# A change to a kernel

A Trainium2 kernel in raw Bass. Each change is traced through the code before it is run; then its result is given, and at the end why.

## The inputs

From the reference program:

~~~python
kernel_name = 'mk_vit_tower_cls_d2_tok_img512_r4_6244b1'
~~~

The reference program's inputs, by name, type and shape:

~~~text
x: float32 [32, 3, 64, 64]
cls_tok: float32 [1, 1, 128]
L0_tok_W: float32 [128, 768]
L0_tok_b: float32 [128]
L0_attn_wq: complex64 [8, 16, 16]
L0_attn_wk: complex64 [8, 16, 16]
L0_attn_wv: complex64 [8, 16, 16]
L0_attn_w1: complex64 [128, 128]
L0_attn_w2: complex64 [128, 128]
L0_attn_gn_scale: float32 [128]
L0_attn_gn_bias: float32 [128]
L0_ffn_gate_w: float32 [8, 128]
L0_ffn_gate_b: float32 [8]
L0_ffn_sw1: float32 [2, 512, 128]
L0_ffn_sb1: float32 [2, 512]
L0_ffn_sw2: float32 [2, 128, 512]
L0_ffn_sb2: float32 [2, 128]
L0_ffn_rw1: float32 [8, 512, 128]
L0_ffn_rb1: float32 [8, 512]
L0_ffn_rw2: float32 [8, 128, 512]
L0_ffn_rb2: float32 [8, 128]
L1_attn_w_qkv: float32 [128, 1536]
L1_attn_b_qkv: float32 [1536]
L1_attn_th1: float32 [8, 8]
L1_attn_th2: float32 [8, 8]
L1_attn_w_out: float32 [512, 128]
L1_attn_b_out: float32 [128]
L1_ffn_Wg: float32 [128, 32]
L1_ffn_W1: float32 [32, 128, 128]
L1_ffn_b1: float32 [32, 128]
L1_ffn_W2: float32 [32, 128, 128]
L1_ffn_b2: float32 [32, 128]
~~~

## The kernel

This version passes the check below. Parts that the changes do not touch are left out, as marked.

~~~python
from contextlib import ExitStack
import numpy as np
import concourse.bass as bass
from concourse import mybir
F32 = mybir.dt.float32
I32 = mybir.dt.int32
U32 = mybir.dt.uint32
F32R = mybir.dt.float32r
BF16 = mybir.dt.bfloat16
ALU = mybir.AluOpType
ACT = mybir.ActivationFunctionType
AX = mybir.AxisListType
B, S, D = 32, 17, 128
T = B * S
IMGS = 7
GT = IMGS * S
G = -(-T // GT)
# ... lines 18 to 26 left out
EM = 32
CAP = int(np.ceil(1.25 * 2 * T / EM))
SLOTS = CAP + CAP % 2
CHUNK = 8
QS = EM // CHUNK
CW = CHUNK * SLOTS
# ... lines 33 to 42 stand in the diff
def cols(g):
    return slice(g * GT, g * GT + rows(g))
def build(nc, dram, out):
    with ExitStack() as ctx:
        def sb(name, shape, dt=F32):
            return ctx.enter_context(nc.sbuf_tensor(name, shape, dt))
        def sb_in(scope, name, shape, dt=F32):
            return scope.enter_context(nc.sbuf_tensor(name, shape, dt))
        def sem(name):
            return ctx.enter_context(nc.semaphore(name))
        ps = ctx.enter_context(nc.psum_tensor("ps", [128, 8, 512], F32))
# ... lines 54 to 56 left out
        iota = sb("iota", [GT, EM])
# ... lines 58 to 75 left out
        router_w = sb("router_w", [128, EM])
        before = sb("before", [GT, GT], BF16)
# ... lines 78 to 80 left out
        pair_sel = sb("pair_sel", [EM, EM // 2, PAIR], BF16)
        own_row = sb("own_row", [2 * CHUNK, CHUNK])
        ones_r = sb("ones_r", [2 * CHUNK, 128], F32R)
        moe_b1 = sb("moe_b1", [128, EM])
        moe_b2 = sb("moe_b2", [EM, D])
        h = sb("h", [GT, G, D])
        xn = sb("xn", [GT, G, D])
        xT = sb("xT", [128, T])
# ... lines 89 to 91 left out
        probs = sb("probs", [GT, G, EM])
        picked = sb("picked", [GT, G, EM], BF16)
        second = sb("second", [GT, G, EM])
        top8 = sb("top8", [GT, G, 8])
        top_i = sb("top_i", [GT, G, 8], U32)
        top_f = sb("top_f", [GT, G, 8])
        r_max = sb("r_max", [GT, G])
        r_sum = sb("r_sum", [GT, G])
        weight = sb("weight", [GT, G, EM])
        w_rows = sb("w_rows", [GT, G, WR], F32R)
        w_rowsT = sb("w_rowsT", [WR, T], F32R)
        weightT = sb("weightT", [EM, T])
# ... lines 104 to 114 left out
        slots = sb("slots", [GT, G, EM])
# ... lines 116 to 122 left out
        slotT = sb("slotT", [EM, T], BF16)
        x_hi = sb("x_hi", [GT, G, D], F32R)
        x_lo = sb("x_lo", [GT, G, D], F32R)
# ... lines 126 to 192 left out
        xn_ready = sem("xn_ready")
# ... lines 194 to 198 left out
        xT_ready = sem("xT_ready")
# ... lines 200 to 223 left out
        logits_done = sem("logits_done")
        shifted = sem("shifted")
        exp_ready = sem("exp_ready")
        weight_ready = sem("weight_ready")
        w_turned = sem("w_turned")
        wT_ready = sem("wT_ready")
# ... lines 230 to 262 left out
        attn_turned = sem("attn_turned")
        attnT_ready = sem("attnT_ready")
        pv_done = sem("pv_done")
        ao_ready = sem("ao_ready")
        proj1_done = sem("proj1_done")
# ... lines 268 to 276 stand in the diff
        buf_ready = sem("buf_ready")
        wrow_done = sem("wrow_done")
        wrow_ready = sem("wrow_ready")
        wcast_done = sem("wcast_done")
        mup_done = sem("mup_done")
# ... lines 282 to 294 left out
        def here(eng, *names):
            for n in names:
                eng.wait_ge(loaded[n], 16)
# ... lines 298 to 300 left out
        def _(sp):
# ... lines 302 to 320 left out
            load("iota", iota[:], dram["iota"])
# ... lines 322 to 331 left out
            load("router_w", router_w[:], dram["router_w"])
# ... lines 333 to 345 left out
            sp.wait_ge(xn_ready, 2 * G + 1)
# ... lines 347 to 353 left out
        def _(pool):
            def load(name, dst, src):
                pool.dma_start(dst, src).then_inc(loaded[name], 16)
            nc.gpsimd.memset(h[:, G - 1, :], 0.0)
            nc.gpsimd.memset(sq[:, :, :, E16:E16 + 1], EPS)
# ... lines 359 to 364 stand in the diff
            nc.gpsimd.memset(w_rows[:].bitcast(F32), 1.0).then_inc(zeroed, 1)
            load("embed_rows", embed_rows[:], dram["embed_rows"])
            load("embed_ind", embed_ind[:], dram["embed_ind"])
            load("sign", sign[:], dram["sign"])
            load("gn_scale", gn_scale[:], dram["gn_scale"].partition_broadcast(GT))
            load("gn_bias", gn_bias[:], dram["gn_bias"].partition_broadcast(GT))
            def rstd(nth, groups=range(G)):
                for g in groups:
                    pool.wait_ge(var_ready, nth * G + g + 1)
# ... lines 374 to 378 left out
            load("before", before[:], dram["before"])
            load("ones", ones[:], dram["ones"])
            def split_w1(e, slot, w_use, reuse):
# ... lines 382 to 384 left out
                nc.gpsimd.tensor_tensor(w1_hi[slot][:], w1_slot[slot][:], one[:].to_broadcast([128, FF]),
                                        ALU.mult).then_inc(w1_hi_ready, 1)
                pool.wait_ge(w1_hi_ready, e + 1)
                nc.gpsimd.tensor_tensor(w1_lo[slot][:], w1_slot[slot][:], w1_hi[slot][:].bitcast(F32),
                                        ALU.subtract).then_inc(w1_split, 1)
            def split_w2(e, slot, w_use, spent):
# ... lines 391 to 393 left out
                nc.gpsimd.tensor_tensor(w2_hi[slot][:], w2_slot[slot][:],
                                        one[:].unsqueeze(2).to_broadcast([128, FC, D]), ALU.mult).then_inc(w2_hi_ready, 1)
                pool.wait_ge(w2_hi_ready, e + 1)
                nc.gpsimd.tensor_tensor(w2_lo[slot][:], w2_slot[slot][:], w2_hi[slot][:].bitcast(F32),
                                        ALU.subtract).then_inc(w2_split, 1)
            def gates(g):
# ... lines 400 to 402 left out
                nc.gpsimd.tensor_tensor(gate[0:n, g, :], gate_t[0:n, g, :], swish, ALU.mult).then_inc(gate_step, 1)
                pool.wait_ge(gate_step, 2 * g + 1)
                nc.gpsimd.tensor_tensor(gate[0:n, g, :], gate[0:n, g, :], swish, ALU.add).then_inc(gate_step, 1)
                pool.wait_ge(gate_step, 2 * g + 2)
                nc.gpsimd.tensor_tensor(gate_s[0:n, g, :], gate[0:n, g, :], gn_scale[0:n, :],
                                        ALU.mult).then_inc(gates_ready, 1)
                nc.gpsimd.tensor_tensor(gate_o[0:n, g, :], gate[0:n, g, :], gn_bias[0:n, :],
                                        ALU.mult).then_inc(gates_ready, 1)
            def head_rstd(g):
                n = rows(g)
                pool.wait_ge(gvar_ready, g + 1)
                own = slice(g * H, (g + 1) * H)
                nc.gpsimd.tensor_tensor(gn_rstd[0:n, own], gn_var[0:n, own], minus_half[0:n].to_broadcast([n, H]),
                                        ALU.pow).then_inc(grstd_ready, 1)
            split_w1(0, 0, 16, False)
            here(pool, "own_sel")
            nc.gpsimd.tensor_copy(pick_row[:], own_sel[:].unsqueeze(2).to_broadcast([WR, ER, 128])
                                  ).then_inc(pick_ready, 1)
            here(pool, "gn_scale", "gn_bias")
            nc.gpsimd.tensor_scalar(gn_scale[:], gn_scale[:], 0.5, None, ALU.mult).then_inc(gn_halved, 1)
            nc.gpsimd.tensor_scalar(gn_bias[:], gn_bias[:], 0.5, None, ALU.mult).then_inc(gn_halved, 1)
# ... lines 424 to 439 left out
            for p in range(2):
                pool.wait_ge(hid_hi_ready, p + 1)
                nc.gpsimd.tensor_tensor(hid_lo[:, 0, 2 * p:2 * p + 2, :], hid[:, 0, 2 * p:2 * p + 2, :],
                                        hid_hi[:, 0, 2 * p:2 * p + 2, :].bitcast(F32),
                                        ALU.subtract).then_inc(hid_lo0_ready, 1)
# ... lines 445 to 453 left out
            here(pool, "th1", "th2", "sel_m")
            nc.gpsimd.tensor_tensor(mix_w[:].rearrange("p h g m -> p (h g) m"),
                                    th1[:].unsqueeze(2).to_broadcast([GT, H * H, S]),
                                    sel_m[:].unsqueeze(1).to_broadcast([GT, H * H, S]),
                                    ALU.mult).then_inc(mixw_ready, 1)
            nc.gpsimd.tensor_tensor(mix2_w[:].rearrange("p c h m -> p (c h) m"),
                                    th2[:].rearrange("p c h -> p (c h)").unsqueeze(2).to_broadcast([HC * S, 2 * H, S]),
                                    sel_m[0:HC * S].unsqueeze(1).to_broadcast([HC * S, 2 * H, S]),
# ... lines 462 to 472 stand in the diff
                for g in groups:
                    act.wait_ge(xn_turned, layer * G + g + 1)
                    nc.scalar.copy(xT[:, cols(g)], ps[:, TURN_BANK[layer] + g % 2, 0:rows(g)]).then_inc(xT_ready, 1)
            turn_out(0)
            here(act, "sign")
            for u in (0, 2, 4):
                act.wait_ge(proj_done, u + 1)
                src = ps[:, 0:2, 0:HALF]
                if u == 0:
                    last = nc.scalar.copy(halves(kT[:, 0, :]), src)
# ... lines 483 to 487 left out
            def values_out0(g):
                n = rows(g)
                act.wait_ge(vg_done, g + 1)
                nc.scalar.copy(vg[0:n, g, :], ps[0:n, VG_BANKS[g], 0:3 * D]).then_inc(vg_out, 1)
                nc.scalar.activation(gate_t[0:n, g, :], ps[0:n, VG_BANKS[g], 2 * D:3 * D], ACT.Tanh,
                                     scale=0.5).then_inc(tanh_ready, 1)
            def heads_out(g):
# ... lines 495 to 497 left out
                nc.scalar.copy(yT_raw[:, g % 2, :, 0:rows(g)],
# ... lines 499 to 505 left out
            def z_out(g):
                act.wait_ge(z_turned, g + 1)
                nc.scalar.copy(zT[:, cols(g)], ps[:, 6, 0:rows(g)]).then_inc(zT_ready, 1)
# ... lines 509 to 511 left out
            for i in range(1, G + 6):
# ... lines 513 to 520 left out
                if 0 <= i - 6 < G:
                    turn_out(1, range(i - 6, i - 5))
            act.wait_ge(shifted, 1)
            nc.scalar.activation(probs[:, :, 0:ER], probs[:, :, 0:ER], ACT.Exp).then_inc(exp_ready, 1)
            def gelus(e, parity, split=None, spent=None):
                for c in range(FC):
# ... lines 527 to 531 left out
                    if c % 2:
# ... lines 533 to 535 left out
                        nc.scalar.copy(hid_hi[:, parity, c - 1:c + 1, :],
                                       hid[:, parity, c - 1:c + 1, :]).then_inc(hid_hi_ready, 1)
            here(act, "b1_cols")
# ... lines 539 to 545 left out
            turn_out(2)
            here(act, "b_qk")
# ... lines 548 to 552 left out
            for i in range(G + 2):
                if 0 <= i - 1 < G:
                    g = i - 1
                    act.wait_ge(p_turned, g + 1)
                    nc.scalar.copy(pT[:, g % 2, :, 0:rows(g)],
# ... lines 558 to 562 left out
                    nc.scalar.activation(sm_e[0:n, i % 2], sm_e[0:n, i % 2], ACT.Exp).then_inc(sme_ready, 1)
                if 0 <= i - 2 < G:
                    g = i - 2
                    n = rows(g)
                    for p in range(2):
                        act.wait_ge(attn_turned, 2 * g + p + 1)
# ... lines 569 to 583 stand in the diff
                nc.scalar.copy(slotT[:, cols(g)], ps[0:EM, 3 + g % 4, 0:rows(g)]).then_inc(wT_ready, 1)
            def gathered(q):
                act.wait_ge(gather_done, q + 1)
                nc.scalar.copy(buf[:, q % 2, 0:CW], ps[:, 0, 0:CW]).then_inc(buf_ready, 1)
            gathered(0)
            for g in range(G):
                act.wait_ge(w_turned, 2 * G + g + 1)
                nc.scalar.copy(weightT[0:EM, cols(g)], ps[0:EM, 3 + g % 4, 0:rows(g)]).then_inc(wT_ready, 1)
            here(act, "moe_b1")
            for q in range(QS):
# ... lines 594 to 605 left out
                nc.scalar.copy(o_hi[:, q], ps[0:PAIR, 3, :]).then_inc(mout_hi, 1)
            act.wait_ge(combined, QS)
            nc.scalar.copy(halves(yT[:]), ps[:, 6:8, 0:HALF]).then_inc(yT_ready, 1)
        @blk.vector
        def _(dve):
            steps = [0]
            def step(ins):
                steps[0] += 1
                ins.then_inc(dve_step, 1)
                dve.wait_ge(dve_step, steps[0])
            def stats(nth, g):
                dve.wait_ge(h_joined, nth * G + g + 1)
                nc.vector.bn_stats(bn[:, g, :], h[:, g, :]).then_inc(stats_ready, 1)
            def aggregate(nth, g):
                dve.wait_ge(stats_ready, nth * G + g + 1)
                nc.vector.bn_aggr(mv[:, g, :], bn[:, g, :]).then_inc(aggr_ready, 1)
            def variance(nth, g):
                dve.wait_ge(aggr_ready, nth * G + g + 1)
                nc.vector.tensor_scalar(ln_var[:, g:g + 1], mv[:, g, 1:2], EPS, None,
                                        ALU.add).then_inc(var_ready, 1)
            def normalise(nth, g):
                dve.wait_ge(rstd_ready, nth * G + g + 1)
                nc.vector.tensor_scalar(xn[:, g, :], h[:, g, :], mv[:, g, 0:1], ln_rstd[:, g:g + 1],
                                        ALU.subtract, ALU.mult).then_inc(xn_ready, 1)
            def layernorm(nth, join):
                for t in range(G + 4):
                    if t < G:
                        join(t).then_inc(h_joined, 1)
                    for late, piece in ((1, stats), (2, aggregate), (3, variance), (4, normalise)):
                        if 0 <= t - late < G:
                            piece(nth, t - late)
            def top2(n_experts, nth):
                p = probs[:, :, 0:n_experts]
                shape = [GT, G, n_experts]
                step(nc.vector.tensor_reduce(r_max[:], p, AX.X, ALU.max))
                nc.vector.tensor_tensor(p, p, r_max[:].unsqueeze(2).to_broadcast(shape),
                                        ALU.subtract).then_inc(shifted, 1)
                dve.wait_ge(exp_ready, nth)
                step(nc.vector.tensor_reduce(r_sum[:], p, AX.X, ALU.add))
                step(nc.vector.reciprocal(r_sum[:], r_sum[:]))
                step(nc.vector.tensor_tensor(p, p, r_sum[:].unsqueeze(2).to_broadcast(shape), ALU.mult))
                for g in range(G):
                    last = nc.vector.max(top8[:, g, :], probs[:, g, 0:n_experts])
                step(last)
                for g in range(G):
                    last = nc.vector.max_index(top_i[:, g, :], top8[:, g, :], probs[:, g, 0:n_experts])
                step(last)
                step(nc.vector.tensor_copy(top_f[:], top_i[:]))
                numbers = iota[:, 0:n_experts].unsqueeze(1).to_broadcast(shape)
                nc.vector.tensor_tensor(picked[:, :, 0:n_experts], numbers,
# ... lines 656 to 668 stand in the diff
                dve.wait_ge(embed_done, g + 1)
                return nc.vector.tensor_copy(h[0:rows(g), g, :], ps[0:rows(g), g, 0:D])
            layernorm(0, embedded)
            here(dve, "decay", "sign")
            for u in (1, 3, 5):
                dve.wait_ge(proj_done, u + 1)
# ... lines 675 to 677 left out
                elif u == 3:
                    last = nc.vector.tensor_scalar(halves(qT0[:, 1, 0, :]), src, sign[:, 0:1], None, ALU.mult)
                else:
                    last = nc.vector.tensor_scalar(halves(qT0[:, 1, 1, :]), src, -1.0, None, ALU.mult)
                last.then_inc(q_out, 1)
            def decayed(g):
# ... lines 684 to 686 left out
                for r in range(4):
                    dve.wait_ge(s_done, 4 * g + r + 1)
                    src = ps[0:n, r, 0:4 * GT].rearrange("p (j a n) -> p j a n", j=2, a=2)[:, :, :, 0:n]
                    nc.vector.tensor_tensor(sd[0:n, g % 2, r, :, :, 0:n], src,
                                            decay[0:n, r, :, 0:n].unsqueeze(2).to_broadcast([n, 2, 2, n]),
                                            ALU.mult).then_inc(s_out, 1)
            def heads(ap):
                return ap.rearrange("p (h e) -> p h e", h=H)
            def head_var(g):
                n = rows(g)
                dve.wait_ge(sq_ready, g + 1)
                nc.vector.tensor_reduce(gn_var[0:n, g * H:(g + 1) * H], sq[0:n, g % 2], AX.X,
                                        ALU.add).then_inc(gvar_ready, 1)
            def gate_heads(g):
                n = rows(g)
                dve.wait_ge(gates_ready, 2 * g + 2)
                nc.vector.tensor_tensor(z[0:n, g, :], ps[0:n, 5, 0:D], gate_s[0:n, g, :],
                                        ALU.mult).then_inc(yc_gated, 1)
            def scale_heads(g):
# ... lines 706 to 708 left out
                nc.vector.tensor_tensor(heads(z[0:n, g, :]), heads(z[0:n, g, :]),
                                        gn_rstd[0:n, g * H:(g + 1) * H].unsqueeze(2).to_broadcast([n, H, E16]),
                                        ALU.mult).then_inc(z_scaled, 1)
            def offset_heads(g):
                n = rows(g)
                dve.wait_ge(z_scaled, g + 1)
                nc.vector.tensor_tensor(z[0:n, g, :], z[0:n, g, :], gate_o[0:n, g, :], ALU.add).then_inc(z_ready, 1)
            def retained(g):
                n = rows(g)
                dve.wait_ge(ret_done, g + 1)
                nc.vector.tensor_tensor(h[0:n, g, :], ps[0:n, 7, 0:D], h[0:n, g, :], ALU.add).then_inc(h_joined, 1)
            def token_hi(g):
                dve.wait_ge(xT_ready, G + g + 1)
                nc.vector.tensor_copy(xT_hi[:, cols(g)], xT[:, cols(g)]).then_inc(xT_hi_ready, 1)
            def token_lo(g):
                own = cols(g)
                dve.wait_ge(xT_hi_ready, g + 1)
                nc.vector.tensor_tensor(xT_lo[:, own], xT[:, own], xT_hi[:, own].bitcast(F32),
                                        ALU.subtract).then_inc(xT_lo_ready, 1)
            for i in range(G + 8):
# ... lines 729 to 738 left out
                if 0 <= i - 5 < G:
                    normalise(1, i - 5)
# ... lines 741 to 752 left out
            here(dve, "gate_b", "iota")
            dve.wait_ge(logits_done, G)
            nc.vector.tensor_tensor(probs[:, 0:G - 1, 0:ER],
                                    ps[0:GT, 4, 0:(G - 1) * ER].rearrange("p (g e) -> p g e", e=ER),
                                    gate_b[:].unsqueeze(1).to_broadcast([GT, G - 1, ER]), ALU.add)
            step(nc.vector.tensor_tensor(probs[0:n, G - 1, 0:ER], ps[0:n, 4, (G - 1) * ER:G * ER],
                                         gate_b[0:n, :], ALU.add))
            top2(ER, 1)
            step(nc.vector.tensor_tensor(weight[:, :, 0:ER], picked[:, :, 0:ER], probs[:, :, 0:ER], ALU.mult))
            step(nc.vector.tensor_copy(w_rows[:, :, 0:ER], weight[:, :, 0:ER]))
            nc.vector.tensor_tensor(w_rows[:, :, ER:2 * ER], weight[:, :, 0:ER],
                                    w_rows[:, :, 0:ER].bitcast(F32), ALU.subtract).then_inc(weight_ready, 1)
            def low(e, parity, p):
                dve.wait_ge(hid_hi_ready, e * 2 + (p + 1))
                nc.vector.tensor_tensor(hid_lo[:, parity, 2 * p:2 * p + 2, :], hid[:, parity, 2 * p:2 * p + 2, :],
                                        hid_hi[:, parity, 2 * p:2 * p + 2, :].bitcast(F32),
                                        ALU.subtract).then_inc(hid_lo_ready, 1)
# ... lines 770 to 773 left out
            def combine0(e, parity):
                for a in range(2):
                    half = slice(a * HALF, (a + 1) * HALF)
                    dve.wait_ge(down_done, e * 2 + (3 + a))
                    nc.vector.tensor_tensor(scaled[:, half], ps[:, 6 - 2 * parity + a, 0:HALF],
                                            w_all[:, bass.ds(e - NS, 1), half].rearrange("p a n -> p (a n)"),
                                            ALU.mult).then_inc(scaled_ready, 1)
                    dve.wait_ge(scaled_ready, e * 2 + (a - 3))
                    nc.vector.tensor_tensor(acc[:, half], acc[:, half], scaled[:, half],
                                            ALU.add).then_inc(down_used, 1)
            for g in range(G):
                dve.wait_ge(w_turned, g + 1)
                nc.vector.tensor_copy(w_rowsT[:, cols(g)], ps[0:WR, 4 + g % 4, 0:rows(g)]).then_inc(wT_ready, 1)
# ... lines 787 to 812 left out
            def experts_joined(g):
                n = rows(g)
                dve.wait_ge(acc_turned, g + 1)
                return nc.vector.tensor_tensor(h[0:n, g, :], ps[0:n, g, 0:D], h[0:n, g, :],
                                               ALU.add)
            layernorm(2, experts_joined)
            here(dve, "b_out", "b_v", "block", "block_scaled")
            dve.wait_ge(xn_ready, 3 * G)
            step(nc.vector.tensor_tensor(h[:], h[:], b_out[:].unsqueeze(1).to_broadcast([GT, G, D]), ALU.add))
            def values_out(g):
                n = rows(g)
                dve.wait_ge(v_done, g + 1)
                nc.vector.tensor_tensor(v1[0:n, g, :], ps[0:n, V_BANKS[g % 4], :], b_v[0:n, :],
                                        ALU.add).then_inc(v_out, 1)
            def mask_dots(g):
                n = rows(g)
                if g >= 2:
                    dve.wait_ge(mix_done, g - 1)
                for p in range(2):
                    dve.wait_ge(dots_done, 2 * g + p + 1)
                    src = ps[0:n, p, 0:4 * GT].rearrange("p (c n) -> p c n", c=4)[:, :, 0:n]
# ... lines 834 to 839 stand in the diff
            mask_dots(1)
            values_out(2)
            for i in range(G + 3):
                if i >= 4:
                    aggregate(3, i - 4)
                    variance(3, i - 4)
                if i < G:
# ... lines 847 to 849 left out
                    step(nc.vector.tensor_reduce(sm_max[0:n, i % 2], mixed, AX.X, ALU.max))
                    nc.vector.tensor_tensor(sm_e[0:n, i % 2], mixed,
                                            sm_max[0:n, i % 2].unsqueeze(2).to_broadcast([n, H, S]),
                                            ALU.subtract).then_inc(mix_read, 1)
                if i < G:
                    dve.wait_ge(sme_ready, i + 1)
                    step(nc.vector.tensor_reduce(sm_sum[0:n, i % 2], sm_e[0:n, i % 2], AX.X, ALU.add))
                    step(nc.vector.reciprocal(sm_sum[0:n, i % 2], sm_sum[0:n, i % 2]))
                    nc.vector.tensor_tensor(sm_p[0:n, i % 2], sm_e[0:n, i % 2],
                                            sm_sum[0:n, i % 2].unsqueeze(2).to_broadcast([n, H, S]),
                                            ALU.mult).then_inc(smp_ready, 1)
                if i >= 4:
                    normalise(3, i - 4)
# ... lines 863 to 868 stand in the diff
                    dve.wait_ge(proj1_done, g + 1)
                    nc.vector.tensor_tensor(h[0:m, g, :], ps[0:m, 6, 0:D], h[0:m, g, :],
                                            ALU.add).then_inc(h_joined, 1)
                    stats(3, g)
                if 2 <= i + 1 < G:
                    mask_dots(i + 1)
                if 0 <= i - 1 < G:
# ... lines 876 to 879 left out
                        dve.wait_ge(attn_turned, 2 * g - 2)
                    for p in range(2):
                        src = ps[0:m, 5, 0:H * S].rearrange("p (h m) -> p h m", h=H)[:, 4 * p:4 * p + 4]
                        nc.vector.tensor_tensor(
                            attn[0:m, g % 2, 4 * p:4 * p + 4, 0:m].rearrange("p h (b m) -> p h b m", m=S),
# ... lines 885 to 919 stand in the diff
                    return
                m = rows(g)
                if q >= 2:
                    dve.wait_ge(wrow_done, q - 1)
                nc.vector.tensor_tensor(
                    disp[0:m, q % 2, g].rearrange("p (e c) -> p e c", e=CHUNK),
# ... lines 926 to 934 stand in the diff
            nc.vector.tensor_tensor(w_hl[:, :, CHUNK:2 * CHUNK], w_q, w_hl[:, :, 0:CHUNK].bitcast(F32),
                                    ALU.subtract).then_inc(w_split, 1)
            def slot_weights(q):
                dve.wait_ge(wrow_done, q + 1)
                if q >= 2:
                    dve.wait_ge(wcast_done, q - 1)
                nc.vector.tensor_tensor(
                    wrow[:, q % 2].rearrange("p (e c) -> p e c", e=CHUNK),
                    ps[0:2 * CHUNK, 2, 0:CW].rearrange("p (e c) -> p e c", e=CHUNK),
                    own_row[:].unsqueeze(2).to_broadcast([2 * CHUNK, CHUNK, SLOTS]),
                    ALU.mult).then_inc(wrow_ready, 1)
            def backs(q, units):
                for u in range(8 * q + units[0], 8 * q + units[1]):
# ... lines 948 to 950 left out
                    nc.vector.tensor_scalar(halves(back[:, (u // 2) % 8, :])[:, u % 2],
                                            ps[0:PAIR, 4 + u % 2, 0:HALF],
                                            slot_col[:, 0:1], None, ALU.is_equal).then_inc(back_ready, 1)
            def low_out(q):
                dve.wait_ge(mout_hi, q + 1)
                nc.vector.tensor_tensor(o_lo[:, q], ps[0:PAIR, 3, :], o_hi[:, q].bitcast(F32),
                                        ALU.subtract).then_inc(mout_lo, 1)
            dve.wait_ge(gaps_zero, 1)
            onehots(1, 0)
            onehots(1, 1)
            slot_weights(0)
            for g in range(2, G):
                onehots(1, g)
            for q in range(QS):
# ... lines 965 to 968 left out
                onehots(q + 2, 0)
                backs(q, (2, 3))
                onehots(q + 2, 1)
                backs(q, (3, 4))
                dve.wait_ge(wcast_done, q + 1)
                for half in range(2):
                    dve.wait_ge(relu_ready, 2 * q + half + 1)
                    last = nc.vector.tensor_tensor(
                        mhid[:, q, :, 2 * half * SLOTS:(2 * half + 1) * SLOTS],
                        ps[:, 2, 0:CW].rearrange("p (e c) -> p e c", e=CHUNK)[:, half::2],
                        pre[:].rearrange("p (e c) -> p e c", e=CHUNK)[:, half::2], ALU.mult)
                last.then_inc(mhid_ready, 1)
                backs(q, (4, 5))
                onehots(q + 2, 2)
                backs(q, (5, 6))
                onehots(q + 2, 3)
# ... lines 985 to 988 left out
                onehots(q + 2, 4)
                if q == QS - 2:
                    step(nc.vector.tensor_reduce(r_max[:], weight[:], AX.X, ALU.add))
                    nc.vector.tensor_scalar(fallback[:], r_max[:], 1e-12, None, ALU.is_le)
                    step(nc.vector.tensor_scalar(kept[:], r_max[:], 1e-12, None, ALU.is_gt))
                    for g in range(G):
                        last = nc.vector.scalar_tensor_tensor(h[:, g, :], xn[:, g, :], fallback[:, g:g + 1],
                                                              h[:, g, :], ALU.mult, ALU.add)
                    step(last)
            low_out(QS - 1)
            for g in range(G):
                n = rows(g)
                dve.wait_ge(y_turned, g + 1)
                nc.vector.scalar_tensor_tensor(ymoe[0:n, g, :], ps[0:n, g, 0:D], kept[0:n, g:g + 1],
                                               h[0:n, g, :], ALU.mult, ALU.add).then_inc(result_ready, 1)
        @blk.tensor
        def _(pe):
            def mm(out_, lhsT, rhs, first=True, last=True):
                return nc.tensor.matmul(out_, lhsT, rhs, start=first, stop=last)
            def turn(ready, base, src, turned, evacuated, after=False, bank=5, banks=2, groups=range(G), between=None,
                     fill_bank=None):
                for g in groups:
                    n = rows(g)
                    pe.wait_ge(ready, base[g])
                    if g >= banks or after:
                        pe.wait_ge(evacuated[0], evacuated[1] + max(g + 1 - banks, 0))
                    nc.tensor.transpose(ps[0:src.shape[2], bank + g % banks, 0:n], src[0:n, g, :],
                                        ident[0:n, 0:n]).then_inc(turned, 1)
                    if between is not None and g >= 1:
                        between(g - 1)
                    if fill_bank is not None and g < G - 1:
                        fill(2, fill_bank)
            def turn_tokens(layer, groups=range(G), between=None):
                turn(xn_ready, [layer * G + g + 1 for g in range(G)], xn, xn_turned, (xT_ready, layer * G),
                     bank=TURN_BANK[layer], banks=2, groups=groups, between=between, fill_bank=FILL_BANK[layer])
            def fill(count, bank):
                for _ in range(count):
                    mm(ps[:, bank, :], filler[:, 0:128], filler[:])
# ... lines 1027 to 1035 left out
            for g in range(G):
                n = rows(g)
                mm(ps[0:n, g, 0:D], patchesT[:, KC - 1, cols(g)], patch_w[:, KC - 1, :], False, False)
                mm(ps[0:n, g, 0:D], embed_ind[:, 0:n], embed_rows[:], False, True).then_inc(embed_done, 1)
# ... lines 1040 to 1043 left out
            pe.wait_ge(xT_ready, G)
# ... lines 1045 to 1051 left out
            def values_gates(g):
                if g >= 3:
                    pe.wait_ge(tanh_ready, g - 2)
                mm(ps[0:rows(g), VG_BANKS[g], 0:3 * D], xT[:, cols(g)], w_vg[:]).then_inc(vg_done, 1)
# ... lines 1056 to 1065 left out
            def retain(g):
# ... lines 1067 to 1071 left out
                for j in range(2):
                    for a in range(2):
                        for r in range(4):
                            at = a * D + (4 * j + r) * E16
# ... lines 1076 to 1097 left out
            def retention_out(g):
# ... lines 1099 to 1102 left out
                else:
                    pe.wait_ge(h_joined, G + g)
                mm(ps[0:n, 7, 0:D], zT[:, cols(g)], w_ret_out[:]).then_inc(ret_done, 1)
            def logits(layer, g, bank, w):
                n_e = w.shape[1]
                pe.wait_ge(xT_ready, layer * G + g + 1)
                mm(ps[0:rows(g), bank, g * n_e:(g + 1) * n_e], xT[:, cols(g)], w[:]).then_inc(logits_done, 1)
# ... lines 1110 to 1182 left out
            pe.wait_ge(wT_ready, G)
# ... lines 1184 to 1204 left out
            fill(10, 7)
            turn_tokens(2)
            here(pe, "w_qkv", "w_out")
            pe.wait_ge(xT_ready, 3 * G)
            for u in range(8):
                if u >= 2:
                    pe.wait_ge(qk_out, u - 1)
                for a in range(2):
                    last = mm(ps[:, 2 * (u % 2) + a, 0:HALF], w_qkv[:, u * 128:(u + 1) * 128],
                              xT[:, a * HALF:(a + 1) * HALF])
                last.then_inc(qk_done, 1)
            def values(g):
                if g >= len(V_BANKS):
                    pe.wait_ge(v_out, g - len(V_BANKS) + 1)
                mm(ps[0:rows(g), V_BANKS[g % 4], :], xT[:, cols(g)], w_qkv[:, 2 * H * DH:]).then_inc(v_done, 1)
            pe.wait_ge(qk_out, 8)
            pe.wait_ge(mixw_ready, 2)
            def dots(g):
# ... lines 1223 to 1225 left out
                for c in range(4):
                    for p in range(2):
                        last = mm(ps[0:n, p, c * GT:c * GT + n], k1T[64 * p:64 * p + 64, c, cols(g)],
                                  qT[64 * p:64 * p + 64, c, cols(g)])
                        if c == 3:
                            last.then_inc(dots_done, 1)
            def mix(g):
# ... lines 1233 to 1236 left out
                for hh in range(H):
                    last = mm(ps[0:n, 2, 0:H * S], dots_m[0:n, g % 2, hh % 2, hh // 2, 0:n],
# ... lines 1239 to 1250 left out
            def mix2(g):
                n = rows(g)
                pe.wait_ge(pT_ready, g + 1)
                for c in range(2):
                    last = mm(ps[0:n, 5, 0:H * S], pT[:, g % 2, c, 0:n],
# ... lines 1256 to 1269 left out
            def attend(g):
# ... lines 1271 to 1274 left out
                for hh in range(H):
                    last = mm(ps[64 * (hh % 2):64 * (hh % 2) + 64, 3, (hh // 2) * GT:(hh // 2) * GT + n],
                              v1[0:n, g, hh * DH:(hh + 1) * DH], attnT[0:n, g % 2, hh // 4, hh % 4, 0:n])
                last.then_inc(pv_done, 1)
            def project(g):
                n = rows(g)
                pe.wait_ge(ao_ready, g + 1)
                if g >= 1:
                    pe.wait_ge(h_joined, 3 * G + g)
# ... lines 1284 to 1289 stand in the diff
            dots(1)
            values(2)
            for i in range(G + 3):
                if i < G:
                    mix(i)
                if i == 0:
                    values(3)
# ... lines 1297 to 1336 stand in the diff
                        pe.wait_ge(onehot_ready, q * G + g + 1)
                    last = mm(ps[:, 0, 0:CW], x[0:n, g, :], disp[0:n, q % 2, g, :],
                              g == 0 and part == 0, g == G - 1 and part == 1)
                if part == 1:
                    last.then_inc(gather_done, 1)
            def weight_rows(q):
                if q >= 1:
                    pe.wait_ge(mhid_ready, q)
                for g in range(G):
                    n = rows(g)
                    last = mm(ps[0:2 * CHUNK, 2, 0:CW], w_hl[0:n, g * QS + q, :], disp[0:n, q % 2, g, :],
                              g == 0, g == G - 1)
                last.then_inc(wrow_done, 1)
            def moe_up(q, part):
                if part == 0:
# ... lines 1352 to 1355 left out
                for e in range(4 * part, 4 * part + 4):
                    last = mm(ps[:, 1, e * SLOTS:(e + 3) * SLOTS], m1[:, q * CHUNK + e, :],
                              buf[:, q % 2, e * SLOTS:(e + 3) * SLOTS])
                if part == 1:
                    last.then_inc(mup_done, 1)
            def weight_cast(q):
                pe.wait_ge(wrow_ready, q + 1)
                mm(ps[:, 2, 0:CW], ones_r[:], wrow[:, q % 2, :]).then_inc(wcast_done, 1)
            def moe_down(q, part):
                if part == 0:
# ... lines 1366 to 1368 left out
                for p in (2 * part, 2 * part + 1):
                    for half in range(2):
                        last = mm(ps[0:PAIR, 3, p * D:(p + 1) * D],
                                  mhid[:, q, p, half * SLOTS:half * SLOTS + PAIR],
                                  m2[:, q * CHUNK + 2 * p + half, :], half == 0, half == 1)
                if part == 1:
                    last.then_inc(mdown_done, 1)
            def spread(u):
                if u >= 2:
                    pe.wait_ge(back_ready, u - 1)
                mm(ps[0:PAIR, 4 + u % 2, 0:HALF], pair_sel[:, u // 2, :],
                   slotT[:, (u % 2) * HALF:(u % 2 + 1) * HALF]).then_inc(spread_done, 1)
            def combine(q, part):
                if part == 0:
# ... lines 1383 to 1386 left out
                o = (o_hi, o_lo)[part]
                for p in range(4):
                    for a in range(2):
                        last = mm(ps[:, 6 + a, 0:HALF], o[:, q, p * D:(p + 1) * D],
                                  back[:, (4 * q + p) % 8, a * HALF:(a + 1) * HALF], False,
                                  q == QS - 1 and p == 3 and part == 1)
                if part == 1:
# ... lines 1394 to 1398 left out
            turn(weight_ready, [2] * G, weight, w_turned, (wT_ready, 2 * G), True, bank=3, banks=4)
            for q in range(QS):
                moe_up(q, 0)
                if q == 0:
                    pe.wait_ge(wT_ready, 3 * G)
# ... lines 1404 to 1432 left out
            for g in range(G):
                nc.tensor.transpose(ps[0:rows(g), g, 0:D], yT[:, cols(g)], ident[:]).then_inc(y_turned, 1)
def lay_out(i):
# ... lines 1436 to 1465 left out
    at = np.arange(GT)
# ... lines 1467 to 1519 left out
~~~

## The check

Each version is built for the chip and then run in the instruction-level simulator with its race detector on. The run must end, and the outputs must be finite and agree with the reference within bounds. A version can fail by a data race, a semaphore race, a deadlock, NaN or inf, wrong values, a read of memory that it has not written, or a refusal by the build. The simulator fills memory that was never written with NaN and refuses most reads of bytes that still belong to an earlier tile.

## Change 1, to the kernel above

~~~diff
--- before.py
+++ after.py
@@ -33,10 +33,11 @@
 PAIR = 2 * SLOTS
 FAR = 64
 TURN_BANK = (5, 0, 5, 0)
-FILL_BANK = (7, None, 7, 2)
+FILL_BANK = (7, None, 7, None)
 VG_BANKS = (5, 6, 7, 5, 6)
 RSQRT_SEED = 0x5F3759DF
 V_BANKS = (4, 7, 3, 6)
+LOGIT_BANKS = (7, 4, 3, 2, 7)
 EPS = 1e-5
 def rows(g):
     return min(GT, T - g * GT)
@@ -268,9 +269,11 @@
         h_joined = sem("h_joined")
         picked_ready = sem("picked_ready")
         rank_done = sem("rank_done")
+        kept_ready = sem("kept_ready")
         slots_ready = sem("slots_ready")
         gaps_zero = sem("gaps_zero")
         x_split = sem("x_split")
+        x_low = sem("x_low")
         w_split = sem("w_split")
         onehot_ready = sem("onehot_ready")
         gather_done = sem("gather_done")
@@ -359,6 +362,7 @@
             nc.gpsimd.memset(probs[:], 0.0)
             nc.gpsimd.memset(slots[:], 0.0)
             nc.gpsimd.memset(second[:], 0.0)
+            nc.gpsimd.memset(picked[:], 0.0)
             nc.gpsimd.memset(ones_r[:].bitcast(F32), 1.0)
             nc.gpsimd.memset(one[:], 1.0)
             nc.gpsimd.memset(minus_half[:], -0.5)
@@ -462,11 +466,13 @@
                                     ALU.mult).then_inc(mixw_ready, 1)
             rstd(2)
             rstd(3)
+            for part, gs in enumerate((slice(0, G - 1), slice(G - 1, G))):
+                pool.wait_ge(x_split, part + 1)
+                nc.gpsimd.tensor_tensor(x_lo[:, gs], xn[:, gs], x_hi[:, gs].bitcast(F32),
+                                        ALU.subtract).then_inc(x_low, 1)
             pool.wait_ge(xn_ready, 4 * G)
             nc.gpsimd.memset(buf[:, :, CW:], 0.0)
             nc.gpsimd.memset(mhid[:], 0.0).then_inc(gaps_zero, 1)
-            pool.wait_ge(x_split, 1)
-            nc.gpsimd.tensor_tensor(x_lo[:], xn[:], x_hi[:].bitcast(F32), ALU.subtract).then_inc(x_split, 1)
         @blk.scalar
         def _(act):
             def turn_out(layer, groups=range(G)):
@@ -569,15 +575,22 @@
                         nc.scalar.copy(attnT[0:n, g % 2, p, :, 0:n],
                                        ps[0:n, 4 + 3 * p, 0:4 * GT].rearrange("p (c n) -> p c n", c=4)[:, :, 0:n]
                                        ).then_inc(attnT_ready, 1)
+                if i == G + 1:
+                    turn_out(3, range(1, 2))
                 if 0 <= i - 2 < G:
                     g = i - 2
                     act.wait_ge(pv_done, g + 1)
                     nc.scalar.copy(aoT[:, g % 2, :, 0:rows(g)],
                                    ps[:, 3, 0:4 * GT].rearrange("p (c n) -> p c n", c=4)[:, :, 0:rows(g)]
                                    ).then_inc(ao_ready, 1)
-            turn_out(3)
-            nc.scalar.copy(x_hi[:], xn[:]).then_inc(x_split, 1)
-            act.wait_ge(shifted, 2)
+                if i == G:
+                    turn_out(3, range(0, 1))
+            turn_out(3, range(2, G - 1))
+            act.wait_ge(xn_ready, 4 * G - 1)
+            nc.scalar.copy(x_hi[:, 0:G - 1], xn[:, 0:G - 1]).then_inc(x_split, 1)
+            turn_out(3, range(G - 1, G))
+            nc.scalar.copy(x_hi[:, G - 1:G], xn[:, G - 1:G]).then_inc(x_split, 1)
+            act.wait_ge(shifted, 1 + G)
             nc.scalar.activation(probs[:], probs[:], ACT.Exp).then_inc(exp_ready, 1)
             for g in range(G):
                 act.wait_ge(w_turned, G + g + 1)
@@ -656,13 +669,8 @@
                                         top_f[:, :, 0:1].to_broadcast(shape), ALU.is_equal)
                 step(nc.vector.tensor_tensor(second[:, :, 0:n_experts], numbers,
                                              top_f[:, :, 1:2].to_broadcast(shape), ALU.is_equal))
-                ins = nc.vector.tensor_tensor(picked[:, :, 0:n_experts], picked[:, :, 0:n_experts],
-                                              second[:, :, 0:n_experts], ALU.add)
-                if nth == 2:
-                    ins.then_inc(picked_ready, 1)
-                    dve.wait_ge(picked_ready, 1)
-                else:
-                    step(ins)
+                step(nc.vector.tensor_tensor(picked[:, :, 0:n_experts], picked[:, :, 0:n_experts],
+                                             second[:, :, 0:n_experts], ALU.add))
             nc.vector.memset(filler[:], 1.0).then_inc(filler_ready, 1)
             dve.wait_ge(zeroed, 1)
             def embedded(g):
@@ -834,6 +842,27 @@
                     nc.vector.tensor_tensor(dots_m[0:n, g % 2, p, :, 0:n], src,
                                             block_scaled[0:n, 0:n].unsqueeze(1).to_broadcast([n, 4, n]),
                                             ALU.mult).then_inc(dots_out, 1)
+            def pick(g):
+                n = rows(g)
+                dve.wait_ge(logits_done, G + g + 1)
+                logit = ps[0:n, LOGIT_BANKS[g], 0:EM]
+                step(nc.vector.max(top8[0:n, g, :], logit))
+                nc.vector.tensor_scalar(probs[0:n, g, :], logit, top8[0:n, g, 0:1], None,
+                                        ALU.subtract).then_inc(shifted, 1)
+                step(nc.vector.max_index(top_i[0:n, g, :], top8[0:n, g, :], logit))
+                step(nc.vector.tensor_copy(top_f[0:n, g, 0:2], top_i[0:n, g, 0:2]))
+                step(nc.vector.tensor_scalar(second[0:n, g, :], iota[0:n], top_f[0:n, g, 0:1], None, ALU.is_equal))
+                nc.vector.scalar_tensor_tensor(picked[0:n, g, :], iota[0:n], top_f[0:n, g, 1:2], second[0:n, g, :],
+                                               ALU.is_equal, ALU.add).then_inc(picked_ready, 1)
+            def place(g):
+                n = rows(g)
+                dve.wait_ge(rank_done, g + 1)
+                rank = ps[0:n, 5, g * EM:(g + 1) * EM]
+                nc.vector.scalar_tensor_tensor(second[0:n, g, :], rank, float(CAP), picked[0:n, g, :], ALU.is_lt,
+                                               ALU.mult).then_inc(kept_ready, 1)
+                dve.wait_ge(kept_ready, g + 1)
+                nc.vector.scalar_tensor_tensor(slots[0:n, g, :], rank, float(FAR), second[0:n, g, :], ALU.subtract,
+                                               ALU.mult).then_inc(slots_ready, 1)
             mask_dots(0)
             values_out(0)
             values_out(1)
@@ -863,6 +892,8 @@
                 if i == 0:
                     values_out(3)
                     values_out(4)
+                if i == G + 2:
+                    pick(0)
                 if i >= 3:
                     g = i - 3
                     m = rows(g)
@@ -885,35 +916,6 @@
                             src.unsqueeze(2).to_broadcast([m, 4, m // S, S]),
                             block[0:m, 0:m].rearrange("p (b m) -> p b m", m=S).unsqueeze(1).to_broadcast(
                                 [m, 4, m // S, S]), ALU.mult).then_inc(attn_ready, 1)
-            aggregate(3, G - 1)
-            variance(3, G - 1)
-            normalise(3, G - 1)
-            n = rows(G - 1)
-            dve.wait_ge(logits_done, 2 * G)
-            nc.vector.tensor_copy(probs[:, 0:G - 1, :],
-                                  ps[0:GT, 7, 0:(G - 1) * EM].rearrange("p (g e) -> p g e", e=EM))
-            step(nc.vector.tensor_copy(probs[0:n, G - 1, :], ps[0:n, 7, (G - 1) * EM:G * EM]))
-            top2(EM, 2)
-            step(nc.vector.tensor_tensor(r_sum[:], top8[:, :, 0], top8[:, :, 1], ALU.add))
-            step(nc.vector.tensor_scalar(r_sum[:], r_sum[:], 1e-9, None, ALU.max))
-            step(nc.vector.reciprocal(r_sum[:], r_sum[:]))
-            step(nc.vector.tensor_tensor(probs[:], probs[:], r_sum[:].unsqueeze(2).to_broadcast([GT, G, EM]),
-                                         ALU.mult))
-            dve.wait_ge(rank_done, 1)
-            spans = [(GT, slice(0, G - 1), (G - 1) * EM), (n, slice(G - 1, G), EM)]
-            for rws, gs, width in spans:
-                at = gs.start * EM
-                last = nc.vector.scalar_tensor_tensor(
-                    second[0:rws, gs].rearrange("p g e -> p (g e)"), ps[0:rws, 5, at:at + width], float(CAP),
-                    picked[0:rws, gs].rearrange("p g e -> p (g e)"), ALU.is_lt, ALU.mult)
-            step(last)
-            for rws, gs, width in spans:
-                at = gs.start * EM
-                last = nc.vector.scalar_tensor_tensor(
-                    slots[0:rws, gs].rearrange("p g e -> p (g e)"), ps[0:rws, 5, at:at + width], float(FAR),
-                    second[0:rws, gs].rearrange("p g e -> p (g e)"), ALU.subtract, ALU.mult)
-            last.then_inc(slots_ready, 1)
-            nc.vector.tensor_tensor(weight[:], second[:], probs[:], ALU.mult).then_inc(weight_ready, 1)
             here(dve, "slot_row", "slot_col", "own_row")
             def onehots(q, g):
                 if q >= QS:
@@ -926,9 +928,35 @@
                     slots[0:m, g, q * CHUNK:(q + 1) * CHUNK].unsqueeze(2).to_broadcast([m, CHUNK, SLOTS]),
                     slot_row[0:m].unsqueeze(1).to_broadcast([m, CHUNK, SLOTS]),
                     ALU.is_equal).then_inc(onehot_ready, 1)
+            aggregate(3, G - 1)
+            variance(3, G - 1)
+            place(0)
+            normalise(3, G - 1)
+            pick(1)
+            place(1)
+            pick(2)
             dve.wait_ge(slots_ready, 1)
-            for g in range(G):
-                onehots(0, g)
+            onehots(0, 0)
+            place(2)
+            pick(3)
+            dve.wait_ge(slots_ready, 2)
+            onehots(0, 1)
+            place(3)
+            pick(4)
+            dve.wait_ge(slots_ready, 3)
+            onehots(0, 2)
+            place(4)
+            dve.wait_ge(slots_ready, G)
+            onehots(0, 3)
+            onehots(0, 4)
+            dve.wait_ge(exp_ready, 2)
+            step(nc.vector.tensor_tensor(probs[:], probs[:], picked[:], ALU.mult))
+            step(nc.vector.tensor_reduce(r_sum[:], probs[:], AX.X, ALU.add))
+            step(nc.vector.tensor_scalar(r_sum[:], r_sum[:], 1e-9, None, ALU.max))
+            step(nc.vector.reciprocal(r_sum[:], r_sum[:]))
+            step(nc.vector.tensor_tensor(probs[:], probs[:], r_sum[:].unsqueeze(2).to_broadcast([GT, G, EM]),
+                                         ALU.mult))
+            nc.vector.tensor_tensor(weight[:], second[:], probs[:], ALU.mult).then_inc(weight_ready, 1)
             dve.wait_ge(weight_ready, 2)
             w_q = weight[:].rearrange("p g (q e) -> p (g q) e", q=QS)
             step(nc.vector.tensor_copy(w_hl[:, :, 0:CHUNK], w_q))
@@ -1284,6 +1312,11 @@
                 for c in range(4):
                     last = mm(ps[0:n, 6, 0:D], aoT[:, g % 2, c, 0:n], w_out[:, c, :], c == 0, c == 3)
                 last.then_inc(proj1_done, 1)
+            def choose(g):
+                pe.wait_ge(xT_ready, 3 * G + g + 1)
+                if g == G - 1:
+                    pe.wait_ge(picked_ready, 1)
+                mm(ps[0:rows(g), LOGIT_BANKS[g], 0:EM], xT[:, cols(g)], router_w[:]).then_inc(logits_done, 1)
             dots(0)
             values(0)
             values(1)
@@ -1297,40 +1330,53 @@
                     values(4)
                 if 0 <= i - 1 < G:
                     turn_probs(i - 1)
-                if i == G + 2:
-                    here(pe, "router_w")
-                    turn_tokens(3, range(3))
                 if i >= 3:
                     project(i - 3)
                 if 0 <= i - 2 < G:
                     turn_attn(i - 2)
+                if i == G + 1:
+                    here(pe, "router_w")
+                    turn_tokens(3, range(1, 2))
+                    choose(0)
                 if 2 <= i + 1 < G:
                     dots(i + 1)
                 if 0 <= i - 1 < G:
                     mix2(i - 1)
                 if 0 <= i - 2 < G:
                     attend(i - 2)
-            for g in range(3):
-                logits(3, g, 7, router_w)
-            turn_tokens(3, range(3, G), lambda g: logits(3, g, 7, router_w) if g >= 3 else None)
-            logits(3, G - 1, 7, router_w)
+                if i == G:
+                    turn_tokens(3, range(0, 1))
             here(pe, "before", "ones", "moe_b2")
-            fill(22, 2)
-            pe.wait_ge(picked_ready, 1)
-            for g in range(G):
-                n = rows(g)
+            def rank(g):
+                n = rows(g)
+                pe.wait_ge(picked_ready, g + 1)
                 for f in range(g):
                     mm(ps[0:n, 5, g * EM:(g + 1) * EM], ones[:, 0:n], picked[:, f, :], f == 0, False)
-                last = mm(ps[0:n, 5, g * EM:(g + 1) * EM], before[0:n, 0:n], picked[0:n, g, :], g == 0, True)
-            last.then_inc(rank_done, 1)
-            turn(slots_ready, [1] * G, slots, w_turned, (wT_ready, G), bank=3, banks=4)
+                mm(ps[0:n, 5, g * EM:(g + 1) * EM], before[0:n, 0:n], picked[0:n, g, :], g == 0,
+                   True).then_inc(rank_done, 1)
+            turn_tokens(3, range(2, 3))
+            choose(1)
+            turn_tokens(3, range(3, 4))
+            choose(2)
+            rank(0)
+            choose(3)
+            pe.wait_ge(h_joined, 4 * G)
+            fill(4, 6)
+            turn_tokens(3, range(4, 5))
+            fill(2, 6)
+            choose(4)
+            for g in range(1, G):
+                rank(g)
+                fill(2, 6)
+            turn(slots_ready, [G] * G, slots, w_turned, (wT_ready, G), bank=3, banks=4)
             here(pe, "m1", "m2", "pair_sel")
-            pe.wait_ge(x_split, 2)
             def gather(q, part):
                 if part == 0:
                     if q >= 1:
                         pe.wait_ge(buf_ready, q)
                 x = (x_hi, x_lo)[part]
+                if q == 0:
+                    pe.wait_ge((x_split, x_low)[part], 2)
                 for g in range(G):
                     n = rows(g)
                     if part == 0:
~~~

### Trace

1. The diff, hunk by hunk.
- Constants: `FILL_BANK[3]` becomes None; `LOGIT_BANKS = (7, 4, 3, 2, 7)` is new.
- Semaphores: `kept_ready`, `x_low`.
- Pool: memset of `picked`; the `x_lo` subtract is split in two, counted on `x_low`.
- ACT: `turn_out(3)` is spread over loop trips G and G+1 and the code after the loop; `x_hi` is made in two parts; Exp waits `shifted` at 1+G.
- DVE: the `nth == 2` path of `top2` goes; `pick`, `place` per group are new; the second router tail is rewritten.
- PE: `choose`, `rank` per group; the transposes of layer 3 are moved; `gather` waits `x_split`/`x_low`.

2. Numbers. T = 544, GT = 119, G = 5, and rows are 119 four times, then 68. CAP = 43, SLOTS = 44, CW = 352. LOGIT_BANKS has five entries for five groups.

3. Pool memset of `picked`. It stands before the memset that carries `zeroed`, and DVE waits `zeroed` before its first use. Rows 68..118 of group 4 later hold finite layer-1 values. `pick` writes only `0:n`, and the full-tile `probs[:]` multiply then reads finite bytes there.

4. `x_split`/`x_low`. ACT copies `x_hi[:, 0:4]` after `xn_ready` 19, then group 4 after `turn_out(3, range(4, 5))`, which waits `xn_turned` 20 and so `xn_ready` 20. Pool waits 1 then 2 and increments `x_low` twice. `gather(0, part)` waits 2 on each. The counts agree, and `rstd(3)` stands before these waits on Pool, so normalise is not blocked by them.

5. `pick(g)` operands. The logits are in PSUM, `top8` in SBUF, so each DVE instruction has one PSUM tensor input. The dependent chain max, max_index, copy, is_equal is separated by `step`. The shift into `probs` depends on `top8`, which has been waited for. `shifted` reaches 1 + 5 = 6, as ACT waits. `picked` is `(iota == top_f1) + second`, which is the old sum.

6. Bank 5 between `rank` and `place`. Could PE write rank(1) while DVE reads rank(0)? `rank(1)` does `pe.wait_ge(picked_ready, g + 1)` = 2, incremented by `pick(1)`, which DVE issues after `place(0)`. VectorE is strict FIFO in the Trainium skill's tensor engine page, so the read is past. The middle trip is the same: `place(2)` precedes `pick(3)`, and `rank(3)` waits 4. The last: `place(3)` precedes `pick(4)`, and `rank(4)` waits 5. Closed by that wait. `rank(0)` against the mix2 read of bank 5: `pick(0)` follows that read on DVE.

7. Layer-3 transposes, TURN_BANK 0, so banks 0 and 1. Group 0 waits `xn_ready` 16, from `normalise(3, 0)` in DVE trip i = 4. The last `mask_dots(4)` read of banks 0 and 1 is in trip 3. Group 2 waits `xT_ready` 15 + 1 = 16, group 3 waits 17, group 4 waits 18, which matches two alternating banks.

8. Deadlock over the moved pieces. PE trip 5 ends with the transpose of group 0; ACT trip 5 ends with `turn_out(3, range(0, 1))`, giving `xT_ready` 16. PE trip 6 transposes group 1 after `xn_ready` 17, from DVE trip 5. ACT trip 6 takes it with `turn_out(3, range(1, 2))`, giving 17. `pick(0)` in DVE trip 7 needs `logits_done` 6, from `choose(0)` in PE trip 6. `project(4)` in PE trip 7 does not need `pick(0)`. No cycle appears.

9. `choose(g)` banks against earlier readers, starting with g = 0, bank 7. Who read bank 7 last? ACT evacuates attention transposes with
`ps[0:n, 4 + 3 * p, 0:4 * GT]`, so p = 0 uses bank 4 and p = 1 uses bank 7. In PE trip i = 6 = G + 1 the order is `project(3)`, `turn_attn(4)`, `turn_tokens(3, range(1, 2))`, `choose(0)`, and only then `attend(4)`. So the transposes of attention group 4 have just been put in bank 7, 68 partitions by up to 476 columns, when `choose(0)` comes to write `ps[0:119, 7, 0:32]`.

10. Does `choose(0)` wait for ACT's copy out of bank 7? Its wait is `pe.wait_ge(xT_ready, 3 * G + g + 1)` = 16. The `picked_ready` wait is only for g = G-1. ACT gives `xT_ready` its 16th increment in its trip i = 5, at `if i == G: turn_out(3, range(0, 1))`. The `attnT` copy of group 4 with p = 1 runs in ACT trip 6, after `act.wait_ge(attn_turned, 2 * g + p + 1)` = 10. So the 16 arrives before that copy and says nothing of it.

11. Could another PE wait between them cover it? `turn_tokens(3, range(1, 2))` waits `xn_ready` 17 only; g = 1 is below banks = 2, `after` is False, and `fill_bank` is None. `xn_ready` 17 comes from DVE trip 5, which does not follow ACT trip 6. `here(pe, "router_w")` is a load. The body of `turn_attn` is left out. It signals `attn_turned`, and ACT's copy waits for that signal; the printed lines show no wait on that copy before `choose(0)`. `attend(4)`, which must consume `attnT`, comes later on PE.

12. Effect: PE may issue the start matmul into bank 7, columns 0:32, while ACT still has to read head columns 0:68 there, or is reading them. The PSUM page states that a TensorE write and a ScalarE read of one bank and quadrant at once raise a collision, and asks for a semaphore guard by bank. Here there is none. If the matmul lands first, `attnT` of group 4 also takes router logits.

13. The other groups. `choose(1)` on bank 4 waits `xT_ready` 17, which ACT gives after the attnT copies of trip 6. `choose(2)` on bank 3 waits 18, after the aoT copy of `attend(4)`. `choose(3)` on bank 2 follows `rank(0)`, whose `picked_ready` 1 puts DVE past its mix reads. `choose(4)` on bank 7 waits `picked_ready` 1, past `pick(0)`'s reads. Only group 0 is uncovered.

14. Bank 6: `pe.wait_ge(h_joined, 4 * G)` precedes `fill(4, 6)`, so DVE has read the last projection. The turn of `slots` into banks 3 to 6 waits `slots_ready` G, past all picks and places. Gather's bank 0 is covered by `x_split` 2, after `turn_out` of group 4.

15. Weighing. Waits, counts and operands otherwise hold. The one fault is the unordered pair in bank 7: `choose(0)` on PE against the `attnT` copy of group 4, p = 1, on ACT. PE issues it right behind the transposes it would overwrite, so the overlap is likely in time as well as unordered. Wrong values could follow, but a race detector should meet the unordered access first. The forecast is a data race on PSUM bank 7.

Verdict before the run: it fails with a data race (chance of passing: 9 in 100).

### Result

The version failed with a data race.

~~~text
PsumBankConflict: PSUM bank conflict (core 0): Activation READ(ps) and the earlier PE WRITE(ps) both use PSUM bank 7, partitions 0-31, and nothing orders them: the earlier instruction is PE instruction #968 and engine Activation is only synchronized with PE instructions through #966.
Prior Instruction I-2769 :  PE Matmult wait:S[xT_ready]>=16 out=[dt.float32@ps_set+3584:[[4096, 119], [1, 32]]] in=[dt.float32@router_w_set:[[32, 128], [1, 32]], dt.float32@xT_set:[[544, 128], [1, 119]]] start_tensor_calc=True stop_tensor_calc=True tile_size=(128, 128) tile_position=(0, 0)  update:S[logits_done]++1
Current Instruction I-679 : ACT TensorCopy wait:S[attn_turned]>=10 out=[dt.float32@attnT_set+476:[[1904, 68], [119, 4], [1, 68]]] in=[dt.float32@ps_set+3584:[[4096, 68], [119, 4], [1, 68]]]  update:S[attnT_ready]++1
~~~

## Trying a fix

Steps 9 to 12 found this fault: PE's Matmult I-2769, waiting xT_ready>=16, is `choose(0)` in bank 7; Activation's TensorCopy I-679, waiting attn_turned>=10, is the group-4, p = 1 `attnT` copy. PE must wait for its increment, attnT_ready 10.

~~~diff
--- before.py
+++ after.py
@@ -1315,4 +1315,6 @@
             def choose(g):
                 pe.wait_ge(xT_ready, 3 * G + g + 1)
+                if g == 0:
+                    pe.wait_ge(attnT_ready, 2 * G)
                 if g == G - 1:
                     pe.wait_ge(picked_ready, 1)
~~~

Each of five groups gives `attnT_ready` two increments, so 10 follows the bank 7 read. `turn_attn(4)` precedes `choose(0)` on PE and the copy precedes `turn_out(3, range(1, 2))` on ACT, so the earlier wait closes no cycle. The other `choose` banks have covering waits. The remaining risk is a second unordered pair behind the first, or a left-out line that increments `attnT_ready` elsewhere; a pass is more likely. Chance of passing: 83 in 100.

The patched version passed the check.

The run confirms that the pair in bank 7 is now ordered and that no other fault shows in the check; the patched version was not run on a chip. The patch cures the fault: 10 is the count after the last `attnT` copy, p = 1 of group 4. That count is not the only one that would do: `xT_ready` 17, which ACT gives after the same copy, would also order the pair. It gives up only the overlap of `choose(0)` with those copies. The early transposes, banks and per-group routing stay.

## Why change 1 failed

The rule, from the PSUM page of the Trainium skill and the message: two engines on one bank and quadrant must be ordered. In the earlier passing kernel `logits(3, g, 7, router_w)` stood after PE's loop and waited on `xT_ready` increments from a `turn_out(3)` placed after ACT's whole loop, so every attention copy was already past.

On hardware the result can be wrong (not run): the page gives `PSUM_COLLISION` and wrong data for an overlap.

The trace in hindsight. The forecast before the first run was right. Steps 9 and 10 decided it: the bank, then an increment from ACT trip 5 set against a copy in trip 6. Step 11 rested partly on the left-out body of `turn_attn`; the message settles that doubt, since it says that nothing orders the two accesses. Step 13's claim that only group 0 is uncovered was not tested by the failing run, which stopped at this pair; the patched version changes only group 0's wait and passes, which agrees with it.

To carry over. When a matmul is moved earlier, take the last access that each other engine makes to its PSUM bank and quadrants before it, and check that a wait puts the matmul after that access, either directly or through a chain of waits on other engines. An increment that the other engine gives in an earlier trip, before that access, does not cover it.
